# A change to a kernel

A Trainium2 kernel in raw Bass. Each change is traced through the code before it is run; then its result is given, and at the end why.

## The inputs

From the reference program:

~~~python
kernel_name = 'mk_metaformer_d1_conv_nchw256_r4_3e5cf8'
_drawn_inputs = setup_inputs
def setup_inputs(seed: int=0):
    np.random.seed(seed)
    _w = jnp.asarray
    def _rec_inputs():
        import jax
        import jax.numpy as jnp
        _gk = jax.random.key(seed)
        x = -0.0002928 + 1 * jax.random.normal(jax.random.fold_in(_gk, 1), (4, 64, 16, 16), jnp.float32)
        return x
    x = _rec_inputs()
    def _L0_conv_setup():
        import jax, jax.numpy as jnp
        import numpy as np
        B, C, H, W = (4, 64, 16, 16)
        D = 16
        key = jax.random.key(seed)
        ks = jax.random.split(key, 7)
        s_in = 1.0 / np.sqrt(C)
        return {'x': jax.random.normal(ks[0], (B, C, H, W), dtype=jnp.float32), 'wq': jax.random.uniform(ks[1], (D, C), jnp.float32, -s_in, s_in), 'bq': jax.random.uniform(ks[2], (D,), jnp.float32, -s_in, s_in), 'wk': jax.random.uniform(ks[3], (D, C), jnp.float32, -s_in, s_in), 'bk': jax.random.uniform(ks[4], (D,), jnp.float32, -s_in, s_in), 'wv': jax.random.uniform(ks[5], (C, C), jnp.float32, -s_in, s_in), 'bv': jax.random.uniform(ks[6], (C,), jnp.float32, -s_in, s_in)}
    _L0_conv_all = _L0_conv_setup()
    _L0_conv_in = {k: v for k, v in _L0_conv_all.items() if k in ('wq', 'bq', 'wk', 'bk', 'wv', 'bv')}
    del _L0_conv_all
    def _L0_ffn_setup():
        import jax, jax.numpy as jnp
        import numpy as np
        TOP_K = 2
        LN_EPS = 1e-05
        key = jax.random.key(seed)
        ks = jax.random.split(key, 8)
        B, S, D, E, H = (16, 256, 64, 8, 256)
        x = jax.random.normal(ks[0], (B, S, D), dtype=jnp.float32)
        Wr = jax.random.normal(ks[1], (D, E), dtype=jnp.float32) * 0.1
        br = jnp.zeros((E,), dtype=jnp.float32)
        ln_g = jnp.ones((E, D), dtype=jnp.float32)
        ln_b = jnp.zeros((E, D), dtype=jnp.float32)
        W1 = jax.random.normal(ks[2], (E, D, H), dtype=jnp.float32) * (1.0 / np.sqrt(D))
        b1 = jnp.zeros((E, H), dtype=jnp.float32)
        W2 = jax.random.normal(ks[3], (E, H, D), dtype=jnp.float32) * (1.0 / np.sqrt(H))
        b2 = jnp.zeros((E, D), dtype=jnp.float32)
        return {'x': x, 'Wr': Wr, 'br': br, 'ln_g': ln_g, 'ln_b': ln_b, 'W1': W1, 'b1': b1, 'W2': W2, 'b2': b2}
    _L0_ffn_all = _L0_ffn_setup()
    _L0_ffn_in = {k: v for k, v in _L0_ffn_all.items() if k in ('Wr', 'br', 'ln_g', 'ln_b', 'W1', 'b1', 'W2', 'b2')}
    del _L0_ffn_all
    return {'x': x, 'L0_conv_wq': _L0_conv_in['wq'], 'L0_conv_bq': _L0_conv_in['bq'], 'L0_conv_wk': _L0_conv_in['wk'], 'L0_conv_bk': _L0_conv_in['bk'], 'L0_conv_wv': _L0_conv_in['wv'], 'L0_conv_bv': _L0_conv_in['bv'], 'L0_ffn_Wr': _L0_ffn_in['Wr'], 'L0_ffn_br': _L0_ffn_in['br'], 'L0_ffn_ln_g': _L0_ffn_in['ln_g'], 'L0_ffn_ln_b': _L0_ffn_in['ln_b'], 'L0_ffn_W1': _L0_ffn_in['W1'], 'L0_ffn_b1': _L0_ffn_in['b1'], 'L0_ffn_W2': _L0_ffn_in['W2'], 'L0_ffn_b2': _L0_ffn_in['b2']}
def setup_inputs(seed=0):
    import zlib
    import numpy as np
    out = dict(_drawn_inputs(seed))
    spreads = {'L0_ffn_br': (0.0, 0.1),
     'L0_ffn_ln_g': (1.0, 0.2),
     'L0_ffn_ln_b': (0.0, 0.1),
     'L0_ffn_b1': (0.0, 0.1),
     'L0_ffn_b2': (0.0, 0.1)}
    factors = {}
    for name, (base, spread) in spreads.items():
        noise = np.random.default_rng([zlib.crc32(name.encode()), seed]).standard_normal(out[name].shape)
        drawn = base * np.exp(spread * noise) if base else spread * noise
        out[name] = jnp.asarray(drawn.astype(out[name].dtype))
    for name, factor in factors.items():
        out[name] = (out[name] * factor).astype(out[name].dtype)
    return out
~~~

## The kernel

This version passes the check below. Parts that the changes do not touch are left out, as marked.

~~~python
from contextlib import ExitStack
import concourse.bass as bass
from concourse import mybir
F32 = mybir.dt.float32
BF16 = mybir.dt.bfloat16
U32 = mybir.dt.uint32
ALU = mybir.AluOpType
ACT = mybir.ActivationFunctionType
AX_X = mybir.AxisListType.X
P = 128
IMAGES, C, PIX = 4, 64, 256
D = 16
E, HID = 8, 256
HALVES = 2
IMG = IMAGES // HALVES
TOK = IMG * PIX
TILES = TOK // P
PT = PIX // P
J = HID // P
UNITS = E * J
PAIRS = E // 2
STEPS = HALVES * PAIRS
DB = 32
QK = 3 * DB
# ... lines 25 to 49 stand in the diff
        ps_k = [banks[C:P, k, 0:PIX] for k in range(2)]
        ps_qk = [banks[:, k, 0:PIX] for k in range(2)]
        ps_V = [banks[:, k, 0:P] for k in range(2)]
        ps_S = [banks[:, 4 + PT * k:4 + PT * k + PT, 0:PIX] for k in range(2)]
        ps_PT = [banks[:, 4 + PT * k:4 + PT * k + PT, 0:PIX] for k in range(2)]
# ... lines 55 to 68 stand in the diff
        WR = sb("WR", [P, PT, E])
        BV = sb("BV", [P, C])
# ... lines 71 to 82 stand in the diff
        def both(name, shape, dt=F32):
            return [sb(f"{name}{h}", shape, dt) for h in range(HALVES)]
# ... lines 85 to 97 left out
        PR = both("PR", [P, TILES, PIX])
        PTS = both("PTS", [P, IMG, PT, PIX])
        T = both("T", [P, TILES, C])
# ... lines 101 to 110 left out
        LG = both("LG", [P, TILES, E])
# ... lines 112 to 114 left out
        gap = both("gap", [P, TILES])
        th = both("th", [P, TILES])
# ... lines 117 to 136 stand in the diff
        wqk_in = sem("wqk_in")
        bqk_in = sem("bqk_in")
        wv_in = sem("wv_in")
        wr_in = sem("wr_in")
# ... lines 141 to 146 stand in the diff
        out_done = sem("out_done")
# ... lines 148 to 157 stand in the diff
        rs1_ready = sem("rs1_ready")
        x1_ready = sem("x1_ready")
# ... lines 160 to 163 left out
        k_kept = [sem(f"k_kept{i}") for i in range(IMAGES)]
        V_ps = sem("V_ps")
        V_kept = [sem(f"V_kept{i}") for i in range(IMAGES)]
# ... lines 167 to 174 left out
        t_ready = sem("t_ready")
# ... lines 176 to 183 left out
        XF_ready = sem("XF_ready")
# ... lines 185 to 189 left out
        scaled_ready = sem("scaled_ready")
# ... lines 191 to 199 left out
        gate_ready = sem("gate_ready")
        gates_ps = sem("gates_ps")
        gateT_ready = sem("gateT_ready")
        xe_second = sem("xe_second")
        z_first = [sem(f"z_first{q}") for q in range(2)]
# ... lines 205 to 225 stand in the diff
        @block.sync
        def _(sp):
            sp.dma_start(X[:, 0:PT, :], x[:, 0:PT, :]).then_inc(x_in[0], 16)
            sp.dma_start(X[:, PT:TILES, :], x[:, PT:TILES, :]).then_inc(x_in[1], 16)
            sp.dma_start(X[:, TILES:2 * TILES, :], x[:, TILES:2 * TILES, :]).then_inc(x_in[2], 16)
            sp.wait_ge(w_clear, 1)
            for k in range(PT):
                rows = slice(C * k, C * k + C)
                sp.dma_start(WQK[rows, 0, DB * k:DB * k + DB], attn_w[rows, A_WQ:A_WQ + DB]).then_inc(wqk_in, 16)
            for k in range(PT):
                rows = slice(C * k, C * k + C)
                sp.dma_start(WV[rows, k, :], attn_w[rows, A_WV:A_WV + C]).then_inc(wv_in, 16)
            sp.dma_start(BV[:, :], attn_w[:, A_BV:A_BV + C]).then_inc(bv_in, 16)
            sp.dma_start(W1F[:, 0:2, :, :], w1[:, 0:2, :, :]).then_inc(w1_in[0], 16)
            sp.dma_start(PF[:, :], ffn_w).then_inc(ffn_in, 16)
            for k in range(2):
                sp.dma_start(LB[C * k:C * k + C, :], ffn_w[0:C, F_B:F_B + E]).then_inc(lb_in, 16)
            sp.dma_start(W1F[:, 2:E, :, :], w1[:, 2:E, :, :]).then_inc(w1_in[1], 16)
            for k in range(PT):
# ... lines 245 to 282 stand in the diff
                h, im = i // IMG, slice(PT * (i % IMG), PT * (i % IMG) + PT)
                pool.wait_ge(half_ready, 1)
# ... lines 285 to 287 left out
            def second_pow(i):
                h, im = i // IMG, slice(PT * (i % IMG), PT * (i % IMG) + PT)
# ... lines 290 to 297 left out
            def add_bias(h):
                pool.wait_ge(x_in[1 if h == 0 else 2], 16)
                if h == 0:
                    pool.wait_ge(x_in[0], 16)
                pool.wait_ge(bv_in, 16)
                nc.gpsimd.tensor_tensor(XV[h][:, :, :], X[:, TILES * h:TILES * h + TILES, :],
                                        BV[:, :].unsqueeze(1).broadcast_to([P, TILES, C]),
                                        ALU.add).then_inc(xv_ready, 1)
            def stretch(h, e):
                pool.wait_ge(ffn_in, 16)
                pool.wait_ge(lb_in, 32)
                pool.wait_ge(XF_ready, IMG * (h + 1))
                nc.gpsimd.tensor_scalar(XE[h][:, e, :], XF[h][:, :, :].rearrange("p i n -> p (i n)"),
                                        PF[:, F_G + e:F_G + e + 1], LB[:, e:e + 1],
                                        ALU.mult, ALU.add).then_inc(xe_ready, 1)
            def stretch_second(i):
                pool.wait_ge(ffn_in, 16)
                pool.wait_ge(lb_in, 32)
# ... lines 316 to 327 stand in the diff
            nc.gpsimd.affine_select(out=ident[:, :], in_=ident[:, :], compare_op=ALU.not_equal, fill=1.0,
# ... lines 329 to 342 stand in the diff
            stretch_second(0)
            add_bias(1)
# ... lines 345 to 349 left out
                stretch(0, e)
            second_pow(3)
# ... lines 352 to 361 stand in the diff
                act.wait_ge(x1_ps, i + 1)
                nc.scalar.copy(X1T[i // IMG][:, i % IMG, :], ps_x1[i]).then_inc(X1T_ready, 1)
            def queries(i):
                act.wait_ge(bqk_in, 32)
                act.wait_ge(qk_ps, i + 1)
                nc.scalar.activation(QS[i // IMG][C * (i % IMG):C * (i % IMG) + C, :], ps_q[i % 2], ACT.Identity,
                                     bias=BQK[0:C, 0:1]).then_inc(q_ready, 1)
            def keys(i):
# ... lines 370 to 372 left out
                nc.scalar.activation(KS[i // IMG][C * (i % IMG):C * (i % IMG) + C, :, :].rearrange("p t n -> p (t n)"), ps_k[i % 2],
                                     ACT.Identity, bias=BQK[C:P, 1:2]).then_inc(k_kept[i], 1)
# ... lines 375 to 379 left out
            def exps(i):
                h = i // IMG
                act.wait_ge(nmax_ready, i + 1)
                for t in range(PT):
                    k = PT * (i % IMG) + t
                    last = nc.scalar.activation(PR[h][:, k, :], ps_S[i % 2][:, t, :], ACT.Exp,
                                                bias=nmax[h][:, k:k + 1], accum_out=total[h][:, k:k + 1])
                last.then_inc(prob_ready, 1)
            def probs(i, m):
                act.wait_ge(PT_ps, i + 1)
                nc.scalar.copy(PTS[i // IMG][:, i % IMG, m, :], ps_PT[i % 2][:, m, :]).then_inc(PT_kept[i], 1)
            def stretch_first(i):
# ... lines 392 to 394 left out
                nc.scalar.activation(XE[0][:, 0, P * i:P * i + P], ps_x2[i], ACT.Identity, bias=LB[:, 0:1],
                                     scale=PF[:, F_G:F_G + 1]).then_inc(xe_first, 1)
            def turn_x2(i):
                act.wait_ge(x2_ps, i + 1)
                nc.scalar.copy(XF[i // IMG][:, i % IMG, :], ps_x2[i]).then_inc(XF_ready, 1)
            def gelu_table():
                act.wait_ge(half_ready, 1)
                nc.scalar.activation(warm[:, :], half[0:1, 0, 0:1], ACT.Gelu)
# ... lines 403 to 411 stand in the diff
                    act.wait_ge(z_first[g // J], IMG * 2 * PT)
                else:
                    act.wait_ge(z_ready, 2 * PT * (g // J - 1))
                if g >= RING:
                    act.wait_ge(y_ps, sums_done((g - RING) // (2 * J)))
# ... lines 417 to 430 stand in the diff
                rows = slice(C * k, C * k + C)
                act.dma_start(WQK[rows, k, C:P], attn_w[rows, A_WK:A_WK + C]).then_inc(wqk_in, 16)
# ... lines 433 to 455 left out
            for g in range(0, 6):
                gelu(g)
            tanh(0)
# ... lines 459 to 485 stand in the diff
            def first_stats(i):
                h, n = i // IMG, PT * (i % IMG)
                dve.wait_ge(x_in[min(i, 2)], 16)
                for t in range(n, n + PT):
                    last = nc.vector.bn_stats(st[h][:, t, :], X[:, TILES * h + t, :])
                last.then_inc(st_ready, 1)
            def first_moments(i):
                h, n = i // IMG, PT * (i % IMG)
                dve.wait_ge(st_ready, i + 1)
                for t in range(n, n + PT):
                    last = nc.vector.bn_aggr(mv[h][:, t, :], st[h][:, t, :])
                last.then_inc(mv_ready, 1)
# ... lines 498 to 502 left out
            def first_norm(i):
                h, n = i // IMG, PT * (i % IMG)
                dve.wait_ge(rs1_ready, i + 1)
                for t in range(n, n + PT):
                    last = nc.vector.tensor_scalar(X1[h][:, t, :], X[:, TILES * h + t, :], mv[h][:, t, 0:1],
# ... lines 508 to 568 left out
            def route(h, stage):
# ... lines 570 to 604 left out
                elif stage == 7:
                    dve.wait_ge(iota_ready, 1)
                    dve.wait_ge(topf_ready, h + 1)
                    for k in range(2):
                        last = nc.vector.tensor_tensor(hot[h][:, k, :, :],
# ... lines 610 to 612 left out
                    last.then_inc(hot_ready, 1)
                elif stage == 8:
                    dve.wait_ge(th_ready, h + 1)
                    for k in range(2):
                        last = nc.vector.tensor_scalar(wab[h][:, k, :], th[h][:, :], 0.5 - k, 0.5,
                                                       ALU.mult, ALU.add)
                    last.then_inc(wab_ready, 1)
                elif stage == 9:
                    dve.wait_ge(wab_ready, h + 1)
                    dve.wait_ge(hot_ready, h + 1)
                    for k in range(2):
                        last = nc.vector.tensor_tensor(part[h][:, k, :, :], hot[h][:, k, :, :],
                                                       wab[h][:, k, :].unsqueeze(2).broadcast_to([P, TILES, E]),
                                                       ALU.mult)
# ... lines 627 to 683 stand in the diff
                dve.wait_ge(x2_ps, i + 1)
                nc.vector.tensor_scalar(XE[0][:, 0, P * i:P * i + P], ps_x2[i], PF[:, F_G:F_G + 1], LB[:, 0:1],
                                        ALU.mult, ALU.add).then_inc(xe_first, 1)
# ... lines 687 to 710 stand in the diff
            first_stats(0)
            first_moments(0)
# ... lines 713 to 742 left out
            second_variance(0)
            second_stats(1)
# ... lines 745 to 751 stand in the diff
            invert_sums(3)
# ... lines 753 to 776 left out
            route(0, 10)
# ... lines 778 to 810 stand in the diff
                for _ in range(n):
                    nc.tensor.matmul(banks[:, bank, :], nc.const_aps.tensor(1.0, [P, P], BF16),
                                     nc.const_aps.tensor(1.0, [P, TOK], BF16), start=True, stop=True)
            def turn_x1(i):
# ... lines 815 to 818 left out
                nc.tensor.transpose(ps_x1[i], X1[i // IMG][:, n:n + PT, :].rearrange("p t c -> p (t c)"),
                                    ident[:, :]).then_inc(x1_ps, 1)
            def queries_keys(i):
# ... lines 822 to 825 left out
                for t in range(PT):
                    last = nc.tensor.matmul(ps_qk[i % 2][:, P * t:P * t + P], WQK[:, t, :],
# ... lines 828 to 835 left out
            def scores(*images):
# ... lines 837 to 841 left out
                for i in images:
                    for t in range(PT):
                        rows = slice(C * (i % IMG) + DB * t, C * (i % IMG) + DB * t + DB)
# ... lines 845 to 847 left out
            def turn_probs(i):
                pe.wait_ge(prob_ready, i + 1)
                for m in range(PT):
                    for t in range(PT):
                        last = nc.tensor.transpose(ps_PT[i % 2][:, m, P * t:P * t + P],
                                                   PR[i // IMG][:, PT * (i % IMG) + t, P * m:P * m + P], ident[:, :])
                last.then_inc(PT_ps, 1)
            def attend(i):
# ... lines 856 to 859 left out
                    pe.wait_ge(X1T_ready, 2)
# ... lines 861 to 867 stand in the diff
                    for m in range(PT):
                        for k in range(2):
                            left = P * t + C * k
                            mm = nc.tensor.matmul(ps_O[i][C * k:C * k + C, t, :],
                                                  PTS[i // IMG][:, i % IMG, m, left:left + C],
                                                  V[i // IMG][:, n + m, :], start=(m == 0), stop=(m == PT - 1))
                            if t == PT - 1 and m == PT - 1:
                                mm.then_inc(O_ps, 1)
            def turn_x2(i):
                n = PT * (i % IMG)
                pe.wait_ge(x2_ready, i + 1)
                if i == 0:
                    pe.wait_ge(t_ready, IMG)
                else:
                    pe.wait_ge(XF_ready, i)
                if i == IMG:
                    pe.wait_ge(scaled_ready, 1)
                nc.tensor.transpose(ps_x2[i], X2[i // IMG][:, n:n + PT, :].rearrange("p t c -> p (t c)"),
                                    ident[:, :]).then_inc(x2_ps, 1)
            def logits(h):
# ... lines 888 to 895 stand in the diff
                            rows = slice(C * t, C * t + C)
                            mm = nc.tensor.matmul(banks[C * k:C * k + C, 2 + t, E * i:E * i + E],
                                                  XF[h][rows, i, C * k:C * k + C], WR[rows, t, :],
                                                  start=True, stop=True)
                            if i == IMG - 1:
                                mm.then_inc(L_ps, 1)
            def layer1_first(q, i):
# ... lines 903 to 911 left out
                for j in range(J):
                    for c in range(2):
                        for k in range(PT):
                            rows = slice(C * k, C * k + C)
                            mm = nc.tensor.matmul(ps_z[z_slot(q)][C * c:C * c + C, k, PIX * j + P * i:PIX * j + P * i + P],
                                                  W1F[rows, q, j, C * c:C * c + C], XE[0][rows, q, P * i:P * i + P],
                                                  start=True, stop=True)
                            if j == J - 1:
                                mm.then_inc(z_first[q], 1)
            def layer1(q):
# ... lines 922 to 924 left out
                if q == 2:
# ... lines 926 to 932 stand in the diff
                            rows = slice(C * k, C * k + C)
                            mm = nc.tensor.matmul(ps_z[z_slot(q)][C * c:C * c + C, k, PIX * j:PIX * j + PIX],
                                                  W1F[rows, e, j, C * c:C * c + C], XE[h][rows, e, :],
# ... lines 936 to 1016 stand in the diff
            keep_warm(7, 1)
# ... lines 1018 to 1031 left out
            scores(2, 3)
            values(2)
# ... lines 1034 to 1040 stand in the diff
            turn_x2(1)
            layer1_first(0, 0)
# ... lines 1043 to 1046 left out
            layer1(2)
            attend(3)
# ... lines 1049 to 1081 stand in the diff
    import numpy as np
    tokens = x.reshape(IMAGES, C, PT, P).transpose(3, 0, 2, 1).reshape(P, IMAGES * PT, C)
    a = np.zeros((P, A_END), np.float32)
    f = np.zeros((P, F_END), np.float32)
    for top in (0, C):
        rows = slice(top, top + C)
        for b in range(3):
            a[rows, A_WQ + DB * b:A_WQ + DB * b + D] = L0_conv_wq.T
# ... lines 1090 to 1100 left out
    b2 = np.zeros((C, E, C), np.float32)
    b2[0] = b2[DB] = L0_ffn_b2
# ... lines 1103 to 1124 left out
~~~

## The check

Each version is built for the chip and then run in the instruction-level simulator with its race detector on. The run must end, and the outputs must be finite and agree with the reference within bounds. A version can fail by a data race, a semaphore race, a deadlock, NaN or inf, wrong values, a read of memory that it has not written, or a refusal by the build. The simulator fills memory that was never written with NaN and refuses most reads of bytes that still belong to an earlier tile.

## Change 1, to the kernel above

~~~diff
--- before.py
+++ after.py
@@ -25,25 +25,26 @@
 EPS_C, EPS_T = 1e-6, 1e-5
 WARM = 10
 RING = 16
-SPLIT = 5
 A_WQ, A_WK, A_WV, A_WR, A_BV, A_BQ, A_BK, A_END = 0, QK, 2 * QK, 2 * QK + C, 2 * QK + C + E, \
     2 * QK + 2 * C + E, 2 * QK + 2 * C + E + 1, 2 * QK + 2 * C + E + 2
 F_G, F_B, F_B1, F_BR, F_END = 0, E, 2 * E, 2 * E + UNITS, 3 * E + UNITS
-def slot(t):
-    return IMG * (t % PT) + t // PT
 def tile_of(s):
     return PT * (s % IMG) + s // IMG
 def sums_done(s):
-    return 4 * min(s + 1, SPLIT) + 2 * max(s + 1 - SPLIT, 0)
+    return 2 * (s + 1)
+def z_before(q):
+    return q - 2 if q < 11 else q - 3
+SUMMED = {1: 1, 2: 2, 3: 3, 4: 3, 5: 4}
 def z_slot(q):
-    return 0 if q == 0 else 2 - q % 2
+    if q < 11:
+        return 0 if q == 0 else 2 - q % 2
+    return (3, 1, 2)[(q - 11) % 3]
 def build_block(nc, x, attn_w, ffn_w, w1, w2, b2, out):
     with ExitStack() as ctx:
         def sb(name, shape, dt=F32):
             return ctx.enter_context(nc.sbuf_tensor(name, shape, dt))
         def sem(name):
             return ctx.enter_context(nc.semaphore(name))
-        gates_kept = nc.dram_tensor("gates_kept", [HALVES, E, TOK], F32, kind="Internal").ap()
         banks = ctx.enter_context(nc.psum_tensor("banks", [P, 8, 512], F32))
         ps_x1 = [banks[:, 3 if i == 1 else 2, 0:P] for i in range(IMAGES)]
         ps_q = [banks[0:C, k, 0:P] for k in range(2)]
@@ -55,14 +56,10 @@
         ps_O = [banks[:, k, 0:P].rearrange("p (t c) -> p t c", t=PT) for k in (3, 2, 3, 5)]
         ps_x2 = [banks[:, k, 0:P] for k in (2, 2, 2, 3)]
         ps_L = banks[:, 2:2 + PT, 0:IMG * E].rearrange("p t (i e) -> p i t e", i=IMG)
-        ps_gates = banks[0:TILES * E, 2, 0:P]
-        ps_z = [banks[:, k:k + PT, :] for k in (4, 0, 6)]
-        ps_part = [banks[:, 4 + r, :] for r in range(2)]
-        ps_y = [banks[:, 4 + k, :] for k in range(2)]
-        ps_b2 = banks[:, 3, 0:PAIRS]
-        ps_out = banks[:, 3, :].rearrange("p (t k c) -> p t k c", t=TILES, k=2)
-        ps_last = [banks[:, k, 0:PIX] for k in (2, 6)]
-        ps_end = [banks[:, k, 0:IMG * C].rearrange("p (t c) -> p t c", t=IMG) for k in (3, 0)]
+        ps_gates = banks[0:HALVES * TILES * E, 2, 0:P]
+        ps_bias = [banks[:, 2 + h, 0:PIX].rearrange("p (n c) -> p n c", c=C) for h in range(HALVES)]
+        ps_z = [banks[:, k:k + PT, :] for k in (4, 0, 6, 2)]
+        ps_y = [banks[:, 4 + k, :].rearrange("p (k n c) -> p k n c", k=2, c=C) for k in range(2)]
         X = sb("X", [P, IMAGES * PT, C])
         WQK = sb("WQK", [P, PT, P])
         WV = sb("WV", [P, PT, C])
@@ -71,12 +68,10 @@
         BQK = sb("BQK", [P, 2])
         PF = sb("PF", [P, F_END])
         LB = sb("LB", [P, E])
-        B2F = sb("B2F", [PAIRS, 2 * C])
-        B2T = sb("B2T", [P, PAIRS])
+        B2D = sb("B2D", [HALVES * TILES * E, TILES, C])
         W1F = sb("W1F", [P, E, J, P])
         W2F = sb("W2F", [P, UNITS, C])
         ident = sb("ident", [P, P])
-        fold = sb("fold", [P, C])
         iota = sb("iota", [P, E])
         half = sb("half", [P, 2, PT])
         warm = sb("warm", [1, 1])
@@ -117,20 +112,14 @@
         wab = both("wab", [P, 2, TILES])
         hot = both("hot", [P, 2, TILES, E])
         part = both("part", [P, 2, TILES, E])
-        gate = both("gate", [P, TILES, E])
-        gateT = both("gateT", [TILES * E, P])
+        gate = sb("gate", [P, HALVES, TILES, E])
+        gateT = sb("gateT", [HALVES * TILES * E, P])
         H = sb("H", [P, RING, TOK])
-        GS = [sb(f"GS{s}", [P, TOK]) for s in range(STEPS - 1)]
-        G7 = sb("G7", [P, 2, TOK])
-        HG = sb("HG", [P, 2 * J, TOK])
-        gated = both("gated", [P, TOK])
-        acc = both("acc", [P, TOK])
-        YS = [sb(f"YS{k}", [P, TOK]) for k in range(4)]
-        YA = [sb(f"YA{k}", [P, TOK]) for k in range(2)]
-        B2R = sb("B2R", [P, 2, C])
-        T7 = [sb(f"T7{k}", [P, TILES, C]) for k in range(2)]
-        last_sum = [sb(f"last_sum{k}", [P, PIX]) for k in range(PT)]
-        one_part = sb("one_part", [P, TILES, C])
+        acc = both("acc", [P, 2, TILES, C])
+        prod = [sb(f"prod{k}", [P, 2, TILES, C]) for k in range(2)]
+        base = both("base", [P, TILES, C])
+        half_sum = both("half_sum", [P, TILES, C])
+        rest = [sb(f"rest{k}", [P, TILES, C]) for k in range(4)]
         res = both("res", [P, TILES, C])
         x_in = [sem(f"x_in{k}") for k in range(3)]
         w_clear = sem("w_clear")
@@ -141,6 +130,7 @@
         bv_in = sem("bv_in")
         ffn_in = sem("ffn_in")
         lb_in = sem("lb_in")
+        b2_clear = sem("b2_clear")
         b2_in = sem("b2_in")
         w1_in = [sem(f"w1_in{k}") for k in range(2)]
         w2_in = sem("w2_in")
@@ -148,10 +138,7 @@
         half_ready = sem("half_ready")
         ident_clear = sem("ident_clear")
         ident_ready = sem("ident_ready")
-        fold_ready = sem("fold_ready")
         iota_ready = sem("iota_ready")
-        b2_ps = sem("b2_ps")
-        b2_ready = sem("b2_ready")
         st_ready = sem("st_ready")
         mv_ready = sem("mv_ready")
         var1_ready = sem("var1_ready")
@@ -205,21 +192,12 @@
         z_ready = sem("z_ready")
         h_ready = sem("h_ready")
         y_ps = sem("y_ps")
-        part_kept = sem("part_kept")
-        ysum_ready = sem("ysum_ready")
-        gates_in = [sem(f"gates_in{s}") for s in range(STEPS)]
-        gates_out = [sem(f"gates_out{h}") for h in range(HALVES)]
-        gated_ready = sem("gated_ready")
-        acc_ready = sem("acc_ready")
-        g7_in = sem("g7_in")
-        b2r_in = sem("b2r_in")
-        t7_ready = sem("t7_ready")
-        hg_ready = sem("hg_ready")
-        third_ready = sem("third_ready")
-        last_ps = sem("last_ps")
-        last_ready = sem("last_ready")
-        out_ps = sem("out_ps")
-        end_ps = sem("end_ps")
+        prod_ready = sem("prod_ready")
+        sum_ready = sem("sum_ready")
+        bias_ps = sem("bias_ps")
+        base_ready = sem("base_ready")
+        half_ready_sum = sem("half_ready_sum")
+        rest_ready = sem("rest_ready")
         one_ready = sem("one_ready")
         res_ready = sem("res_ready")
         block = ctx.enter_context(nc.Block())
@@ -245,38 +223,17 @@
                 rows = slice(C * k, C * k + C)
                 sp.dma_start(WR[rows, k, :], attn_w[rows, A_WR:A_WR + E]).then_inc(wr_in, 16)
             sp.dma_start(W2F[:, :, :], w2).then_inc(w2_in, 16)
-            sp.dma_start(B2F[:, :], b2[0, :, :].rearrange("(p k) c -> p (k c)", k=2)).then_inc(b2_in, 16)
-            sp.dma_start(B2R[:, :, :], b2[0, E - 2:E, :].partition_broadcast(P)).then_inc(b2r_in, 16)
-            def keep_gates(h):
-                sp.wait_ge(gateT_ready, h + 1)
-                sp.dma_start(gates_kept[h, :, :].rearrange("e (t n) -> t e n", t=TILES), gateT[h][:, :])\
-                    .then_inc(gates_out[h], 16)
-            def spread_pair(s):
-                h, p = s // PAIRS, s % PAIRS
-                sp.wait_ge(gates_out[h], 16)
-                for k in range(2):
-                    sp.dma_start(GS[s][C * k:C * k + C, :], gates_kept[h, 2 * p + k, :].partition_broadcast(C))\
-                        .then_inc(gates_in[s], 16)
-            def spread_last():
-                sp.wait_ge(gates_out[1], 16)
-                for k in range(2):
-                    sp.dma_start(G7[:, k, :], gates_kept[1, E - 2 + k, :].partition_broadcast(P)).then_inc(g7_in, 16)
-            keep_gates(0)
-            spread_pair(0)
-            spread_pair(1)
-            keep_gates(1)
-            spread_pair(2)
-            spread_pair(3)
-            spread_last()
-            for s in range(PAIRS, STEPS - 1):
-                spread_pair(s)
-            for n in range(0, TILES, PT):
-                sp.wait_ge(res_ready, n // PT + 1)
-                sp.dma_start(out[:, n:n + PT, :], res[0][:, n:n + PT, :]).then_inc(out_done, 16)
+            sp.wait_ge(b2_clear, 1)
+            for h in range(HALVES):
+                for n in range(TILES):
+                    top_row = E * (TILES * h + n)
+                    sp.dma_start(B2D[top_row:top_row + E, n, :], b2[0, :, :]).then_inc(b2_in, 16)
+            sp.wait_ge(res_ready, 1)
+            sp.dma_start(out[:, 0:TILES, :], res[0][:, :, :]).then_inc(out_done, 16)
             for k in range(PT):
-                sp.wait_ge(res_ready, IMG + k + 1)
+                sp.wait_ge(res_ready, 2 + k)
                 sp.dma_start(out[:, TILES + k:2 * TILES:PT, :], res[1][:, k:TILES:PT, :]).then_inc(out_done, 16)
-            sp.wait_ge(out_done, 16 * 2 * HALVES)
+            sp.wait_ge(out_done, 16 * (1 + PT))
         @block.gpsimd
         def _(pool):
             def first_pow(i):
@@ -316,12 +273,6 @@
                 pool.wait_ge(XF_ready, i + 1)
                 nc.gpsimd.tensor_scalar(XE[0][:, 1, P * i:P * i + P], XF[0][:, i, :],
                                         PF[:, F_G + 1:F_G + 2], LB[:, 1:2], ALU.mult, ALU.add).then_inc(xe_second, 1)
-            def add_up(s):
-                h, p = s // PAIRS, s % PAIRS
-                pool.wait_ge(gated_ready, s + 1)
-                if p > 1:
-                    pool.wait_ge(acc_ready, (PAIRS - 1) * h + p - 1)
-                nc.gpsimd.tensor_tensor(acc[h][:, :], acc[h][:, :], gated[s % 2][:, :], ALU.add).then_inc(acc_ready, 1)
             nc.gpsimd.memset(half[:, :, :], -0.5).then_inc(half_ready, 1)
             nc.gpsimd.memset(ident[:, :], 0.0).then_inc(ident_clear, 1)
             pool.wait_ge(ident_clear, 1)
@@ -329,14 +280,13 @@
                                     base=0, pattern=[[-1, P]], channel_multiplier=1).then_inc(ident_ready, 1)
             first_pow(0)
             first_pow(1)
-            pool.wait_ge(ident_ready, 1)
-            nc.gpsimd.tensor_tensor(fold[:, :], ident[:, 0:C], ident[:, C:P], ALU.add).then_inc(fold_ready, 1)
             for e in range(E):
                 last = nc.gpsimd.memset(iota[:, e:e + 1], float(e))
             last.then_inc(iota_ready, 1)
             first_pow(2)
             add_bias(0)
             first_pow(3)
+            nc.gpsimd.memset(B2D[:, :, :], 0.0).then_inc(b2_clear, 1)
             second_pow(0)
             second_pow(1)
             router_pow(0)
@@ -352,10 +302,6 @@
             router_pow(1)
             for e in range(E):
                 stretch(1, e)
-            add_up(1)
-            add_up(2)
-            add_up(3)
-            add_up(5)
         @block.scalar
         def _(act):
             def turn_x1(i):
@@ -403,9 +349,9 @@
             def tanh(h):
                 act.wait_ge(gap_ready, h + 1)
                 nc.scalar.activation(th[h][:, :], gap[h][:, :], ACT.Tanh, scale=0.5).then_inc(th_ready, 1)
-            def turn_gates(h):
-                act.wait_ge(gates_ps, h + 1)
-                nc.scalar.copy(gateT[h][:, :], ps_gates).then_inc(gateT_ready, 1)
+            def turn_gates():
+                act.wait_ge(gates_ps, 1)
+                nc.scalar.copy(gateT[:, :], ps_gates).then_inc(gateT_ready, 1)
             def gelu(g):
                 u, r, j = g % UNITS, g % RING, g % J
                 if g < 2 * J:
@@ -417,14 +363,6 @@
                 nc.scalar.activation(H[:, r, :].rearrange("p (t n) -> p t n", t=PT),
                                      ps_z[z_slot(g // J)][:, :, PIX * j:PIX * j + PIX], ACT.Gelu,
                                      bias=PF[:, F_B1 + u:F_B1 + u + 1]).then_inc(h_ready, 1)
-            def keep_part(s):
-                p = s % PAIRS
-                act.wait_ge(y_ps, sums_done(s))
-                act.wait_ge(b2_ready, 1)
-                if s > 1:
-                    act.wait_ge(ysum_ready, s - 1)
-                nc.scalar.activation(YA[s % 2][:, :], ps_part[1], ACT.Identity, bias=B2T[:, p:p + 1])\
-                    .then_inc(part_kept, 1)
             nc.scalar.activation(warm[:, :], nc.const_aps.tensor(0.0, [1, 1], F32), ACT.Exp)
             act.wait_ge(w_clear, 1)
             for k in range(PT):
@@ -459,27 +397,14 @@
             turn_x2(2)
             for g in range(6, 10):
                 gelu(g)
-            keep_part(0)
-            turn_gates(0)
             turn_x2(3)
             for g in range(10, 13):
                 gelu(g)
             tanh(1)
-            gelu(13)
-            keep_part(1)
-            gelu(14)
-            gelu(15)
-            turn_gates(1)
-            gelu(16)
-            gelu(17)
-            keep_part(2)
-            for g in range(18, 22):
+            for g in range(13, 18):
                 gelu(g)
-            keep_part(3)
-            for g in range(22, 26):
-                gelu(g)
-            keep_part(4)
-            for g in range(26, HALVES * UNITS):
+            turn_gates()
+            for g in range(18, HALVES * UNITS):
                 gelu(g)
         @block.vector
         def _(dve):
@@ -627,57 +552,70 @@
                     last.then_inc(part_ready, 1)
                 elif stage == 10:
                     dve.wait_ge(part_ready, h + 1)
-                    nc.vector.tensor_tensor(gate[h][:, :, :].rearrange("p (q i) e -> p i q e", q=PT),
+                    nc.vector.tensor_tensor(gate[:, h, :, :].rearrange("p (q i) e -> p i q e", q=PT),
                                             part[h][:, 0, :, :].rearrange("p (i q) e -> p i q e", q=PT),
                                             part[h][:, 1, :, :].rearrange("p (i q) e -> p i q e", q=PT),
                                             ALU.add).then_inc(gate_ready, 1)
-            def sum_parts(s):
-                dve.wait_ge(y_ps, sums_done(s))
-                dve.wait_ge(part_kept, s + 1)
-                if s == 4:
-                    dve.wait_ge(gated_ready, 1)
-                nc.vector.tensor_tensor(YS[s % 4][:, :], ps_part[0], YA[s % 2][:, :], ALU.add).then_inc(ysum_ready, 1)
             def weigh(s):
                 h, p = s // PAIRS, s % PAIRS
-                dve.wait_ge(gates_in[s], 32)
-                if p > 0 and s > 2:
-                    dve.wait_ge(acc_ready, (PAIRS - 1) * ((s - 2) // PAIRS) + max((s - 2) % PAIRS, 0))
-                dst = acc[h] if p == 0 else gated[s % 2]
-                if s < SPLIT:
-                    dve.wait_ge(ysum_ready, s + 1)
-                    nc.vector.tensor_tensor(dst[:, :], YS[s % 4][:, :], GS[s][:, :], ALU.mult).then_inc(gated_ready, 1)
+                dve.wait_ge(y_ps, sums_done(s))
+                dve.wait_ge(gate_ready, h + 1)
+                if s > 2:
+                    dve.wait_ge(sum_ready, SUMMED[s - 2])
+                dst = acc[h] if p == 0 else prod[s % 2]
+                nc.vector.tensor_tensor(dst[:, :, :, :], ps_y[s % 2],
+                                        gate[:, h, :, 2 * p:2 * p + 2].rearrange("p n e -> p e n").unsqueeze(3)
+                                        .broadcast_to([P, 2, TILES, C]), ALU.mult).then_inc(prod_ready, 1)
+            def add_up(s):
+                h, p = s // PAIRS, s % PAIRS
+                dve.wait_ge(prod_ready, s + 1)
+                if p > 1:
+                    dve.wait_ge(sum_ready, SUMMED[s - 1])
+                nc.vector.tensor_tensor(acc[h][:, :, :, :], acc[h][:, :, :, :], prod[s % 2][:, :, :, :], ALU.add)\
+                    .then_inc(sum_ready, 1)
+            def add_bias(h):
+                dve.wait_ge(bias_ps, HALVES)
+                dve.wait_ge(t_ready, IMAGES)
+                nc.vector.tensor_tensor(base[h][:, :, :].rearrange("p (q i) c -> p q i c", q=PT),
+                                        ps_bias[h].rearrange("p (q i) c -> p q i c", q=PT),
+                                        T[h][:, :, :].rearrange("p (i q) c -> p q i c", q=PT), ALU.add)\
+                    .then_inc(base_ready, 1)
+            def add_halves(h):
+                dve.wait_ge(sum_ready, SUMMED[PAIRS - 1 if h == 0 else STEPS - 3])
+                nc.vector.tensor_tensor(half_sum[h][:, :, :], acc[h][:, 0, :, :], acc[h][:, 1, :, :], ALU.add)\
+                    .then_inc(half_ready_sum, 1)
+            def finish_first():
+                dve.wait_ge(half_ready_sum, 1)
+                dve.wait_ge(base_ready, HALVES)
+                nc.vector.tensor_tensor(res[0][:, :, :].rearrange("p (i q) c -> p q i c", q=PT),
+                                        half_sum[0][:, :, :].rearrange("p (q i) c -> p q i c", q=PT),
+                                        base[0][:, :, :].rearrange("p (q i) c -> p q i c", q=PT), ALU.add)\
+                    .then_inc(res_ready, 1)
+            def add_base():
+                dve.wait_ge(half_ready_sum, HALVES)
+                dve.wait_ge(base_ready, HALVES)
+                nc.vector.tensor_tensor(rest[0][:, :, :], half_sum[1][:, :, :], base[1][:, :, :], ALU.add)\
+                    .then_inc(rest_ready, 1)
+            def add_seventh(k):
+                dve.wait_ge(prod_ready, STEPS - 1)
+                dve.wait_ge(rest_ready, k + 1)
+                nc.vector.tensor_tensor(rest[k + 1][:, :, :], rest[k][:, :, :], prod[0][:, k, :, :], ALU.add)\
+                    .then_inc(rest_ready, 1)
+            def weigh_last(k, n):
+                dve.wait_ge(y_ps, sums_done(STEPS - 2) + 2 * (TILES * k + n + 1))
+                if k == 0:
+                    dve.wait_ge(rest_ready, 3)
+                    dst, src = rest[3][:, n, :], rest[2][:, n, :]
                 else:
-                    dve.wait_ge(y_ps, sums_done(s))
-                    nc.vector.scalar_tensor_tensor(out=dst[:, :], in0=ps_y[s % 2], scalar=B2T[:, p:p + 1],
-                                                   in1=GS[s][:, :], op0=ALU.add, op1=ALU.mult).then_inc(gated_ready, 1)
-            def weigh_last(n):
-                dve.wait_ge(g7_in, 32)
-                dve.wait_ge(h_ready, HALVES * UNITS - 2 * J + n + 1)
-                nc.vector.tensor_tensor(HG[:, n, :], H[:, (HALVES * UNITS - 2 * J + n) % RING, :], G7[:, n // J, :],
-                                        ALU.mult).then_inc(hg_ready, 1)
-            def last_bias(k):
-                dve.wait_ge(gate_ready, HALVES)
-                dve.wait_ge(b2r_in, 16)
+                    dve.wait_ge(one_ready, n + 1)
+                    dst, src = res[1][:, tile_of(n), :], rest[3][:, n, :]
+                op = nc.vector.scalar_tensor_tensor(out=dst, in0=ps_y[1][:, k, n, :],
+                                                    scalar=gate[:, 1, n, E - 2 + k:E - 1 + k], in1=src,
+                                                    op0=ALU.mult, op1=ALU.add)
                 if k == 0:
-                    dve.wait_ge(t_ready, IMAGES)
-                else:
-                    dve.wait_ge(t7_ready, 1)
-                src = T[1] if k == 0 else T7[0]
-                for n in range(TILES):
-                    t = tile_of(n)
-                    last = nc.vector.scalar_tensor_tensor(out=T7[k][:, t, :], in0=B2R[:, k, :],
-                                                          scalar=gate[1][:, n, E - 2 + k:E - 1 + k],
-                                                          in1=src[:, t, :], op0=ALU.mult, op1=ALU.add)
-                last.then_inc(t7_ready, 1)
-            def add_third():
-                dve.wait_ge(acc_ready, PAIRS)
-                dve.wait_ge(gated_ready, STEPS - 1)
-                nc.vector.tensor_tensor(acc[1][:, :], acc[1][:, :], gated[0][:, :], ALU.add).then_inc(third_ready, 1)
-            def add_last(k):
-                dve.wait_ge(last_ps, 2 * (k + 1))
-                dve.wait_ge(third_ready, 1)
-                nc.vector.tensor_tensor(last_sum[k][:, :], ps_last[k], acc[1][:, PIX * k:PIX * k + PIX], ALU.add)\
-                    .then_inc(last_ready, 1)
+                    op.then_inc(one_ready, 1)
+                elif n % IMG == IMG - 1:
+                    op.then_inc(res_ready, 1)
             def stretch_first(i):
                 dve.wait_ge(ffn_in, 16)
                 dve.wait_ge(lb_in, 32)
@@ -687,24 +625,6 @@
             def turn_x2(i):
                 dve.wait_ge(x2_ps, i + 1)
                 nc.vector.tensor_copy(XF[i // IMG][:, i % IMG, :], ps_x2[i]).then_inc(XF_ready, 1)
-            def turn_b2():
-                dve.wait_ge(b2_ps, 1)
-                nc.vector.tensor_copy(B2T[:, :], ps_b2).then_inc(b2_ready, 1)
-            def finish_part():
-                dve.wait_ge(out_ps, 1)
-                for n in range(0, TILES, PT):
-                    nc.vector.tensor_tensor(one_part[:, n:n + PT, :], ps_out[:, n:n + PT, 0, :],
-                                            T[0][:, n:n + PT, :], ALU.add).then_inc(one_ready, 1)
-            def finish_first():
-                dve.wait_ge(one_ready, TILES // PT)
-                for n in range(0, TILES, PT):
-                    nc.vector.tensor_tensor(res[0][:, n:n + PT, :], ps_out[:, n:n + PT, 1, :],
-                                            one_part[:, n:n + PT, :], ALU.add).then_inc(res_ready, 1)
-            def finish_last(k):
-                dve.wait_ge(end_ps, 2 * (k + 1))
-                dve.wait_ge(t7_ready, 2)
-                nc.vector.tensor_tensor(res[1][:, k:TILES:PT, :], ps_end[k], T7[1][:, k:TILES:PT, :], ALU.add)\
-                    .then_inc(res_ready, 1)
             nc.vector.memset(WQK[:, :, :], 0.0)
             nc.vector.memset(WV[:, :, :], 0.0)
             nc.vector.memset(WR[:, :, :], 0.0).then_inc(w_clear, 1)
@@ -745,7 +665,6 @@
             second_moments(1)
             second_variance(1)
             second_norm(0)
-            turn_b2()
             probs(2, 1)
             second_norm(1)
             invert_sums(2)
@@ -778,33 +697,30 @@
             second_norm(3)
             route(1, 0)
             route(1, 1)
-            sum_parts(0)
+            weigh(0)
             for stage in range(2, 11):
                 route(1, stage)
-            sum_parts(1)
-            last_bias(0)
-            last_bias(1)
-            sum_parts(2)
-            weigh(0)
             weigh(1)
+            add_up(1)
             weigh(2)
-            sum_parts(3)
+            add_up(2)
             weigh(3)
-            sum_parts(4)
+            add_bias(0)
+            add_bias(1)
+            add_up(3)
+            add_halves(0)
+            finish_first()
             weigh(4)
-            finish_part()
-            finish_first()
-            weigh_last(0)
-            weigh_last(1)
             weigh(5)
-            weigh_last(2)
-            weigh_last(3)
+            add_up(5)
+            add_halves(1)
+            add_base()
             weigh(6)
-            add_third()
-            add_last(0)
-            add_last(1)
-            finish_last(0)
-            finish_last(1)
+            add_seventh(0)
+            add_seventh(1)
+            for k in range(2):
+                for n in range(TILES):
+                    weigh_last(k, n)
         @block.tensor
         def _(pe):
             def keep_warm(bank, n):
@@ -861,7 +777,7 @@
                 elif i == 1:
                     pe.wait_ge(X1T_ready, IMAGES)
                 elif i == 2:
-                    pe.wait_ge(b2_ready, 1)
+                    pe.wait_ge(t_ready, 1)
                 else:
                     pe.wait_ge(h_ready, J)
                 for t in range(PT):
@@ -888,8 +804,6 @@
                 pe.wait_ge(wr_in, 32)
                 pe.wait_ge(XF_ready, IMG * (h + 1))
                 pe.wait_ge(t_ready, IMG + 1)
-                if h == 1:
-                    pe.wait_ge(gateT_ready, 1)
                 for i in range(IMG):
                     for k in range(2):
                         for t in range(PT):
@@ -926,7 +840,9 @@
                     pe.wait_ge(PT_kept[3], PT)
                     pe.wait_ge(PT_kept[1], PT)
                 if q > 2:
-                    pe.wait_ge(h_ready, J * (q - 1))
+                    pe.wait_ge(h_ready, J * (z_before(q) + 1))
+                if q == 11:
+                    pe.wait_ge(base_ready, HALVES)
                 for j in range(J):
                     for c in range(2):
                         for k in range(PT):
@@ -936,81 +852,38 @@
                                                   start=True, stop=True)
                             if j == J - 1:
                                 mm.then_inc(z_ready, 1)
-            def turn_gates(h):
-                pe.wait_ge(gate_ready, h + 1)
-                if h == 0:
-                    pe.wait_ge(XF_ready, IMG + 1)
-                else:
-                    pe.wait_ge(gateT_ready, h)
-                nc.tensor.transpose(ps_gates, gate[h][:, :, :].rearrange("p t e -> p (t e)"), ident[:, :])\
+            def turn_gates():
+                pe.wait_ge(gate_ready, HALVES)
+                pe.wait_ge(XF_ready, IMAGES)
+                nc.tensor.transpose(ps_gates, gate[:, :, :, :].rearrange("p h t e -> p (h t e)"), ident[:, :])\
                     .then_inc(gates_ps, 1)
-            def layer2_split(s):
+            def bias():
+                pe.wait_ge(b2_in, 16 * HALVES * TILES)
+                pe.wait_ge(gateT_ready, 1)
+                for h in range(HALVES):
+                    rows = slice(TILES * E * h, TILES * E * h + TILES * E)
+                    nc.tensor.matmul(ps_bias[h].rearrange("p n c -> p (n c)"), gateT[rows, :],
+                                     B2D[rows, :, :].rearrange("p n c -> p (n c)"), start=True, stop=True,
+                                     tile_position=(TILES * E * h, 0)).then_inc(bias_ps, 1)
+            def layer2(s):
                 p = s % PAIRS
                 pe.wait_ge(w2_in, 16)
-                if s == 0:
+                if s == 1:
                     pe.wait_ge(t_ready, IMAGES)
-                else:
-                    pe.wait_ge(ysum_ready, s)
-                pe.wait_ge(h_ready, 2 * J * (s + 1))
-                for j in range(J):
-                    for k in range(2):
-                        for r in range(2):
-                            rows = slice(C * r, C * r + C)
-                            mm = nc.tensor.matmul(ps_part[r][C * k:C * k + C, :], W2F[rows, J * (2 * p + k) + j, :],
-                                                  H[rows, (2 * J * s + J * k + j) % RING, :],
-                                                  start=(j == 0), stop=(j == J - 1))
-                            if j == J - 1:
-                                mm.then_inc(y_ps, 1)
-            def layer2(s):
-                p = s % PAIRS
-                pe.wait_ge(ysum_ready, SPLIT)
-                pe.wait_ge(h_ready, 2 * J * (s + 1))
-                for j in range(J):
-                    for k in range(2):
-                        u = J * (2 * p + k) + j
-                        mm = nc.tensor.matmul(ps_y[s % 2][C * k:C * k + C, :], W2F[:, u, :],
-                                              H[:, (2 * J * s + J * k + j) % RING, :],
-                                              start=(j == 0), stop=(j == J - 1))
-                        if j == J - 1:
-                            mm.then_inc(y_ps, 1)
-            def turn_b2():
-                pe.wait_ge(b2_in, 16)
-                pe.wait_ge(t_ready, 1)
-                nc.tensor.transpose(ps_b2, B2F[:, :], ident[0:PAIRS, 0:PAIRS]).then_inc(b2_ps, 1)
-            def fold_sum():
-                pe.wait_ge(acc_ready, PAIRS - 1)
-                pe.wait_ge(scaled_ready, HALVES)
-                for t in range(TILES):
-                    last = nc.tensor.transpose(ps_out[:, t, :, :].rearrange("p k c -> p (k c)"),
-                                               acc[0][:, P * slot(t):P * slot(t) + P], ident[:, :])
-                last.then_inc(out_ps, 1)
-            def layer2_last(c):
-                pe.wait_ge(hg_ready, 2 * J)
-                if c == 0:
-                    pe.wait_ge(gateT_ready, HALVES)
-                else:
-                    pe.wait_ge(h_ready, HALVES * UNITS)
-                for j in range(J):
-                    for k in range(2):
-                        mm = nc.tensor.matmul(ps_last[c][C * k:C * k + C, :], W2F[:, J * (E - 2 + k) + j, :],
-                                              HG[:, J * k + j, PIX * c:PIX * c + PIX],
-                                              start=(j == 0), stop=(j == J - 1))
-                        if j == J - 1:
-                            mm.then_inc(last_ps, 1)
-            def fold_last(c):
-                pe.wait_ge(fold_ready, 1)
-                pe.wait_ge(last_ready, c + 1)
-                if c == 0:
-                    pe.wait_ge(res_ready, IMG)
-                else:
-                    pe.wait_ge(h_ready, HALVES * UNITS)
-                for k in range(IMG):
-                    for n in range(2):
-                        left = P * k + C * n
-                        mm = nc.tensor.matmul(ps_end[c][C * n:C * n + C, k, :], last_sum[c][:, left:left + C], fold[:, :],
-                                              start=True, stop=True)
-                        if k == IMG - 1:
-                            mm.then_inc(end_ps, 1)
+                if s > 1:
+                    pe.wait_ge(prod_ready, s - 1)
+                for k in range(2):
+                    pe.wait_ge(h_ready, J * (2 * s + k + 1))
+                    for n in range(TILES):
+                        for j in range(J):
+                            for c in range(2):
+                                left = P * n + C * c
+                                mm = nc.tensor.matmul(ps_y[s % 2][C * c:C * c + C, k, n, :],
+                                                      H[:, (2 * J * s + J * k + j) % RING, left:left + C],
+                                                      W2F[:, J * (2 * p + k) + j, :],
+                                                      start=(j == 0), stop=(j == J - 1))
+                                if j == J - 1 and (s == STEPS - 1 or k == 1 and n == TILES - 1):
+                                    mm.then_inc(y_ps, 1)
             keep_warm(4, WARM)
             pe.wait_ge(ident_ready, 1)
             turn_x1(0)
@@ -1034,7 +907,6 @@
             values(3)
             attend(1)
             turn_probs(2)
-            turn_b2()
             turn_probs(3)
             turn_x2(0)
             attend(2)
@@ -1049,33 +921,29 @@
             turn_x2(2)
             layer1(3)
             layer1(4)
-            layer2_split(0)
-            turn_gates(0)
+            layer2(0)
             turn_x2(3)
             layer1(5)
             logits(1)
             layer1(6)
-            layer2_split(1)
+            layer2(1)
             layer1(7)
             layer1(8)
-            turn_gates(1)
-            layer2_split(2)
+            layer2(2)
+            turn_gates()
+            layer2(3)
+            bias()
             layer1(9)
             layer1(10)
-            layer2_split(3)
             layer1(11)
             layer1(12)
-            layer2_split(4)
+            layer2(4)
+            layer2(5)
             layer1(13)
             layer1(14)
-            fold_sum()
-            layer2(5)
             layer1(15)
             layer2(6)
-            layer2_last(0)
-            layer2_last(1)
-            fold_last(0)
-            fold_last(1)
+            layer2(7)
 _OUTS = [((P, IMAGES * PT, C), 'float32')]
 def laid_out(x, L0_conv_wq, L0_conv_bq, L0_conv_wk, L0_conv_bk, L0_conv_wv, L0_conv_bv, L0_ffn_Wr,
              L0_ffn_br, L0_ffn_ln_g, L0_ffn_ln_b, L0_ffn_W1, L0_ffn_b1, L0_ffn_W2, L0_ffn_b2):
~~~

### Trace

1. Hunks in order.
- Constants: `SPLIT` and `slot` go. `sums_done(s)` becomes 2(s+1). `z_before`, `SUMMED` and a rotating `z_slot` arrive, and `gates_kept` in DRAM goes.
- PSUM views: `ps_gates` is 64 rows of bank 2, `ps_bias` is banks 2 and 3, `ps_z` gains banks 2-3, `ps_y` is banks 4 and 5 seen as (k n c).
- SBUF: `B2D` replaces `B2F`/`B2T`. `gate` and `gateT` are single tensors. `acc`, `prod`, `base`, `half_sum` and `rest` replace the spread-gate buffers.
- Semaphores: `b2_clear`, `prod_ready`, `sum_ready`, `bias_ps`, `base_ready`, `half_ready_sum` and `rest_ready` are new.
- SP: eight `B2D` DMAs and three output DMAs.
- Pool: clears `B2D`; `fold` and `add_up` go.
- ACT: one `turn_gates`; `keep_part` goes.
- DVE: `weigh`, `add_up`, `add_bias`, `add_halves`, `finish_first`, `add_base`, `add_seventh`, `weigh_last`.
- PE: `layer2` puts tokens on partitions; one `turn_gates`; `bias`; new order.

2. Sizes: TILES=4, PT=2, J=2, UNITS=16, PAIRS=4, STEPS=8. The removed buffers (`GS`, `HG`, `YS` and others) outweigh the added ones, so space shrinks.

3. Does the z rotation lose data? q=9 uses slot 1 and q=10 uses slot 2. q=11 uses slot 3, q=12 slot 1, q=13 slot 2, q=14 slot 3, q=15 slot 1. The previous users of the last four are 9, 10, 11 and 12, which equal `z_before(q)` = q-3. The wait `J * (z_before(q) + 1)` gives 20, 22, 24 and 26, each covering both gelus of that user. q=11 first enters banks 2-3, whose last readers are the two `add_bias` instructions; `pe.wait_ge(base_ready, HALVES)` covers both.

4. H ring: gelu(16) overwrites slot 0, last read by layer2(0), and waits for y_ps 2. For s<7 the increment fires only at k=1, n=3, j=1, for two c, so two per step. gelu(31) waits sums_done(3)=8. Matmuls complete in program order, so the last increments cover all earlier reads.

5. Layout: z column 256·t+128·i+p makes H's block n equal to 2q+i. `gate` is written as "(q i)", the same order. `tile_of(0..3)` = 0, 2, 1, 3. `res[0]` is written through "(i q)", and `T` is read through "(i q)" into `base` "(q i)". These agree.

6. Bias: transposed gate row = E(4h+n)+e. The DMA puts `b2[0]` at `top_row = E*(TILES*h+n)`, block n, and the remainder is zero after the Pool memset, ordered by `b2_clear`. PE waits for 128 on `b2_in`, the full eight DMAs. The matmuls have K=32 at row positions 0 and 32, and write different banks, 2 and 3, so the row tiles do not share a bank. Bank 2 held `ps_gates`, released by `gateT_ready`; the logits were consumed before `gate_ready` reached 2, and the x2 copies before `XF_ready` 4.

7. Accumulation in `layer2`: for each n the order is j=0 c=0, j=0 c=1, j=1 c=0, j=1 c=1. The two c groups sit in different quadrants, and each n closes before the next n starts. A later start clears bits only, never the finished sums. Values are sound.

8. Buffer reuse on DVE: sum_ready becomes 1, 2, 3, 4 after add_up 1, 2, 3, 5. weigh(3) waits 1 before overwriting `prod[1]`. weigh(5) waits 3. weigh(6) waits 3, past the 2 that released `prod[0]`. add_halves(1) waits 4. `rest_ready` runs 1, 2, 3 and matches its readers.

9. Deadlock? layer2(2) needs weigh(0), which needs gate_ready 1 and y_ps 2, both earlier. PE `turn_gates` needs route(1,10), whose tanh(1) follows gelu(12), fed by layer1(6), already issued. `bias` needs ACT `turn_gates` after gelu(17), fed by layer1(8), also issued. layer1(11) needs `add_bias`, after weigh(3), which needs layer2(3), issued before. layer2(4..7) want prod_ready 3, 4, 5, 6 and h_ready up to 20, 24, 28, 32, all fed. No cycle.

10. Bank 4 and 5 reuse: layer2(0) writes bank 4 after h_ready 2, past the slot-0 gelus. layer2(1) writes bank 5 after t_ready 4, past `ps_O[3]`. layer2(s) then waits prod_ready s-1, i.e. weigh(s-2). attend(2) reuses bank 3 after t_ready 1. In each case the whole bank is quiet before PE writes.

11. Is the bank also quiet when DVE reads it? For s=0..6 `weigh` waits for the end of the step, and the next writer of that bank waits for `prod_ready`. For s=7 it differs. The increment condition `s == STEPS - 1` fires after each (k, n). `weigh_last(0, 0)` waits for 14+2·1=16, reached after two of the sixteen block completions. It then reads `ps_y[1][:, 0, 0, :]`, bank 5, all partitions. PE has no wait on DVE between n=0 and n=1; its only inner wait is `h_ready` before k=1. Hence the matmuls for n=1, 2, 3 write bank 5, same quadrants, while DVE reads columns 0-63.

12. Are those accesses separated otherwise? Their bytes are disjoint, so the sums would stay right under a byte view. The Trainium skill's PSUM page states that TensorE writes and VectorE reads on one bank and quadrant at once raise a collision, even at disjoint columns, and that guarding must be by bank. `rest_ready` 3 may delay the first DVE read, but nothing ties it to the end of layer2(7): prod_ready 7 needs only layer2(6), and PE could be anywhere in step 7. The pair is unordered. For k=1 the same holds: weigh_last(1,0) waits 24 while n=1..3 are being written.

13. Remaining places: output waits 1, 2, 3 match finish_first and n=1, n=3 of the last pass, and `out_done` 48 matches three DMAs. `scalar_tensor_tensor` has one PSUM tensor input and an SBUF scalar, which is legal. `weigh` uses at most three free dimensions.

14. Weighing: values, waits and capacity hold. The one fault is the unordered DVE read of bank 5 against PE writes to the same bank in layer2(7). The forecast is a data race of the PSUM bank kind. The residual doubt is whether the checker counts disjoint columns of one bank.

Verdict before the run: it fails with a data race (chance of passing: 35 in 100).

### Result

The version failed with a data race.

~~~text
PsumBankConflict: PSUM bank conflict (core 0): DVE READ(banks) and the earlier PE WRITE(banks) both use PSUM bank 5, partitions 0-31, and nothing orders them: the earlier instruction is PE instruction #505 and engine DVE is only synchronized with PE instructions through #478.
Prior Instruction I-1334 :  PE Matmult out=[dt.float32@banks_set+3008:[[4096, 64], [1, 64]]] in=[dt.float32@W2F_set+960:[[1024, 128], [1, 64]], dt.float32@H_set+8064:[[8192, 128], [1, 64]]] start_tensor_calc=False stop_tensor_calc=True tile_size=(128, 64) tile_position=(0, 0)  update:S[y_ps]++1
Current Instruction I-641 : DVE TensorScalarPtr wait:S[rest_ready]>=3 out=[dt.float32@rest3_set:[[256, 128], [1, 64]]] in=[dt.float32@banks_set+2560:[[4096, 128], [1, 64]], dt.float32@gate_set+38:[[64, 128], [1, 1]], dt.float32@rest2_set:[[256, 128], [1, 64]]] op0=AluOpType.mult reverse0=False op1=AluOpType.add reverse1=False apply_transpose=False is_tensor_scalar_addr=False is_scalar_tensor_tensor=True is_tensor_tensor_scan=False negate_second_output=False  update:S[one_ready]++1
~~~

## Trying a fix

Steps 11 and 12 found this fault. The DVE read at 2560 is weigh_last(0, 0), synchronized through #478, its y_ps wait of 16; the write at 3008, #505, is layer2(7)'s block k=1, n=3. All eight blocks share bank 5, so every read must wait for step 7's end.

~~~diff
--- before.py
+++ after.py
@@ -603,5 +603,5 @@
                     .then_inc(rest_ready, 1)
             def weigh_last(k, n):
-                dve.wait_ge(y_ps, sums_done(STEPS - 2) + 2 * (TILES * k + n + 1))
+                dve.wait_ge(y_ps, sums_done(STEPS - 2) + 4 * TILES)
                 if k == 0:
                     dve.wait_ge(rest_ready, 3)
~~~

The wait becomes 14 + 16 = 30, exactly what PE posts on `y_ps`: two for each of seven steps, then two for each of eight blocks. No later matmul writes bank 5, and layer2(7) waits on nothing that `weigh_last` supplies, so no cycle arises. Space and values are unchanged. The remaining risk is a fault in the final adds or output DMAs that this conflict hid; their counts agree, so passing is likely. Chance of passing: 88 in 100.

The patched version passed the check.

The run confirms that a wait for 30, all of `layer2(7)`, clears the conflict; the patched version was not run on a chip. The patch cures the fault and gives up the overlap of `weigh_last` with `layer2(7)`; step 7's per-block increments stay but are no longer used one by one. "must wait for step 7's end" holds only while all blocks share bank 5 and PE does not wait for each read.

## Why change 1 failed

Two engines must be ordered per PSUM bank and quadrant, not per address, as the Trainium skill's PSUM page states. That page reports collision errors and wrong read data on trn2, so on a chip the result could be wrong, although the run here reports only the conflict. The earlier kernel had no such early read: `add_last` waited for the whole of `ps_last[c]`.

The trace in hindsight. The forecast was right, and steps 11 and 12 decided it. The message does not print the wait value 16, but its #478 fits it. Step 12 says "prod_ready 7 needs only layer2(6)"; `weigh(6)` also waits for `gate_ready` 2 and `sum_ready` 3. Neither ties DVE to the end of `layer2(7)`, so the finding stands. The failing run settles the doubt left in step 14: the checker does count disjoint columns of one bank. Step 6's claim that the logits are consumed before `gate_ready` 2 rests on left-out `route` lines, and step 10's use of `t_ready` on left-out DVE lines; the patched version's pass reports no conflict there.

To carry over. When a change makes one engine signal per block so that another can start early on PSUM, map each block to its bank. Check that every later block that touches the bank and quadrants in use is ordered: either the early access waits for that block, or the block waits for the access.
